# Rescheduling the RMS-norm square sums and the previous half's output transposes, copies and stores inside the half pipeline

A Trainium2 kernel in raw Bass, reviewed for correctness before it was run.

## The reference

~~~python
import numpy as np
import jax
import jax.numpy as jnp
def _softmax(x, axis=-1):
    return jax.nn.softmax(x, axis=axis)
def _gelu(x):
    return jax.nn.gelu(x, approximate=True)
def _silu(x):
    return jax.nn.silu(x)
def _sigmoid(x):
    return jax.nn.sigmoid(x)
def _layernorm(x, axis=-1, eps=1e-05):
    m = jnp.mean(x, axis=axis, keepdims=True)
    v = jnp.var(x, axis=axis, keepdims=True)
    return (x - m) / jnp.sqrt(v + eps)
def _scatter_add(tgt, idx, src, axis=0):
    return tgt.at[idx].add(src)
def _segment_sum(src, seg, n):
    return jax.ops.segment_sum(src, seg, n)
kernel_name = 'mk_adaln_ffn_d2_seqx_r2_8f540e'
def setup_inputs(seed: int=0):
    np.random.seed(seed)
    _w = jnp.asarray
    def _rec_inputs():
        import jax
        import jax.numpy as jnp
        _rk = jax.random.key(seed)
        x = -0.000125 + 0.9999 * jax.random.normal(jax.random.fold_in(_rk, 1), (4, 1024, 1024), jnp.float32)
        _lenS = 1024 - jax.random.randint(jax.random.fold_in(_rk, 7), (4,), 0, max(1, 1024 // 4) + 1, jnp.int32)
        _lenS2 = 1024 - jax.random.randint(jax.random.fold_in(_rk, 8), (4,), 0, max(1, 1024 // 4) + 1, jnp.int32)
        fside_BxSxS_0 = -1.52775e-05 + 0.999936 * jax.random.normal(jax.random.fold_in(_rk, 11), (4, 1024, 1024), jnp.float32)
        cond_512 = -5.03954e-05 + 1.00559 * jax.random.normal(jax.random.fold_in(_rk, 12), (4, 256), jnp.float32)
        return (x, fside_BxSxS_0, cond_512)
    x, fside_BxSxS_0, cond_512 = _rec_inputs()
    def _L0_cond_setup():
        import jax, jax.numpy as jnp
        from jax import lax
        import numpy as np
        B, T, C, TD = (8, 1024, 1024, 256)
        def _bi_wkv(r, k, v, w, u, time_emb):
            tf = jax.nn.sigmoid(jnp.sum(time_emb, axis=-1))[:, None, None]
            decay = jnp.exp(-jnp.exp(w.astype(jnp.float32)))[None, :] * (0.5 + 0.5 * tf[:, :, 0])
            kf = k.astype(jnp.float32)
            vf = v.astype(jnp.float32)
            ek = jnp.exp(jnp.minimum(kf, 30.0))
            ekv = ek * vf
            def step(carry, x):
                a, b = carry
                ekv_t, ek_t = x
                a = a * decay + ekv_t
                b = b * decay + ek_t
                return ((a, b), (a, b))
            ekv_t = jnp.swapaxes(ekv, 0, 1)
            ek_t = jnp.swapaxes(ek, 0, 1)
            init = (jnp.zeros_like(decay), jnp.zeros_like(decay))
            _, (nf, df) = lax.scan(step, init, (ekv_t, ek_t))
            _, (nb, db) = lax.scan(step, init, (ekv_t, ek_t), reverse=True)
            nf = jnp.swapaxes(nf, 0, 1)
            df = jnp.swapaxes(df, 0, 1)
            nb = jnp.swapaxes(nb, 0, 1)
            db = jnp.swapaxes(db, 0, 1)
            euk = jnp.exp(jnp.minimum(u.astype(jnp.float32)[None, None, :] + kf, 30.0))
            num = nf + nb - ekv + euk * vf
            den = df + db - ek + euk
            base = jax.nn.sigmoid(r.astype(jnp.float32)) * (num / jnp.maximum(den, 1e-08))
            out = base * (0.8 + 0.2 * tf)
            return out.astype(r.dtype)
        key = jax.random.key(seed)
        ks = jax.random.split(key, 6)
        return {'r': jax.random.normal(ks[0], (B, T, C), dtype=jnp.float32), 'k': jax.random.normal(ks[1], (B, T, C), dtype=jnp.float32), 'v': jax.random.normal(ks[2], (B, T, C), dtype=jnp.float32), 'w': jax.random.normal(ks[3], (C,), dtype=jnp.float32), 'u': jax.random.normal(ks[4], (C,), dtype=jnp.float32), 'time_emb': jax.random.normal(ks[5], (B, TD), dtype=jnp.float32)}
    _L0_cond_all = _L0_cond_setup()
    _L0_cond_in = {k: v for k, v in _L0_cond_all.items() if k in ('w', 'u')}
    del _L0_cond_all
    def _L0_ffn_setup():
        import jax, jax.numpy as jnp
        import numpy as np
        key = jax.random.key(seed)
        k1, k2, k3, k4 = jax.random.split(key, 4)
        B, S, D_IN, D_OUT = (4, 2048, 1024, 1024)
        x = jax.random.normal(k1, (B, S, D_IN), dtype=jnp.float32)
        weight = jax.random.normal(k2, (D_OUT, D_IN), dtype=jnp.float32) * 0.02
        scale_weight = jax.random.uniform(k3, (D_OUT,), dtype=jnp.float32, minval=0.5, maxval=1.5)
        bias = jax.random.normal(k4, (D_OUT,), dtype=jnp.float32) * 0.02
        return {'x': x, 'weight': weight, 'scale_weight': scale_weight, 'bias': bias}
    _L0_ffn_all = _L0_ffn_setup()
    _L0_ffn_in = {k: v for k, v in _L0_ffn_all.items() if k in ('weight', 'scale_weight', 'bias')}
    del _L0_ffn_all
    def _L1_cond_setup():
        import jax, jax.numpy as jnp
        from jax import lax
        import numpy as np
        B, T, C, TD = (8, 1024, 1024, 256)
        def _bi_wkv(r, k, v, w, u, time_emb):
            tf = jax.nn.sigmoid(jnp.sum(time_emb, axis=-1))[:, None, None]
            decay = jnp.exp(-jnp.exp(w.astype(jnp.float32)))[None, :] * (0.5 + 0.5 * tf[:, :, 0])
            kf = k.astype(jnp.float32)
            vf = v.astype(jnp.float32)
            ek = jnp.exp(jnp.minimum(kf, 30.0))
            ekv = ek * vf
            def step(carry, x):
                a, b = carry
                ekv_t, ek_t = x
                a = a * decay + ekv_t
                b = b * decay + ek_t
                return ((a, b), (a, b))
            ekv_t = jnp.swapaxes(ekv, 0, 1)
            ek_t = jnp.swapaxes(ek, 0, 1)
            init = (jnp.zeros_like(decay), jnp.zeros_like(decay))
            _, (nf, df) = lax.scan(step, init, (ekv_t, ek_t))
            _, (nb, db) = lax.scan(step, init, (ekv_t, ek_t), reverse=True)
            nf = jnp.swapaxes(nf, 0, 1)
            df = jnp.swapaxes(df, 0, 1)
            nb = jnp.swapaxes(nb, 0, 1)
            db = jnp.swapaxes(db, 0, 1)
            euk = jnp.exp(jnp.minimum(u.astype(jnp.float32)[None, None, :] + kf, 30.0))
            num = nf + nb - ekv + euk * vf
            den = df + db - ek + euk
            base = jax.nn.sigmoid(r.astype(jnp.float32)) * (num / jnp.maximum(den, 1e-08))
            out = base * (0.8 + 0.2 * tf)
            return out.astype(r.dtype)
        key = jax.random.key(seed)
        ks = jax.random.split(key, 6)
        return {'r': jax.random.normal(ks[0], (B, T, C), dtype=jnp.float32), 'k': jax.random.normal(ks[1], (B, T, C), dtype=jnp.float32), 'v': jax.random.normal(ks[2], (B, T, C), dtype=jnp.float32), 'w': jax.random.normal(ks[3], (C,), dtype=jnp.float32), 'u': jax.random.normal(ks[4], (C,), dtype=jnp.float32), 'time_emb': jax.random.normal(ks[5], (B, TD), dtype=jnp.float32)}
    _L1_cond_all = _L1_cond_setup()
    _L1_cond_in = {k: v for k, v in _L1_cond_all.items() if k in ('w', 'u')}
    del _L1_cond_all
    def _L1_ffn_setup():
        import jax, jax.numpy as jnp
        import numpy as np
        from jax import lax
        H = 1024
        I = 512
        E = 32
        K = 4
        SH_I = 1024
        EPS = 1e-06
        def _rmsnorm(x, w, eps=EPS):
            var = jnp.mean(jnp.square(x.astype(jnp.float32)), axis=-1, keepdims=True)
            return (x * lax.rsqrt(var + eps)).astype(x.dtype) * w
        key = jax.random.key(seed)
        ks = jax.random.split(key, 8)
        s = lambda d: 1.0 / np.sqrt(d)
        return {'x': jax.random.normal(ks[0], (2, 1024, H), jnp.float32), 'norm_w': jnp.ones((H,), jnp.float32), 'router_w': jax.random.normal(ks[1], (E, H), jnp.float32) * s(H), 'w1': jax.random.normal(ks[2], (E, H, 2 * I), jnp.float32) * s(H), 'w2': jax.random.normal(ks[3], (E, I, H), jnp.float32) * s(I), 'sg': jax.random.normal(ks[4], (H, SH_I), jnp.float32) * s(H), 'su': jax.random.normal(ks[5], (H, SH_I), jnp.float32) * s(H), 'sd': jax.random.normal(ks[6], (SH_I, H), jnp.float32) * s(SH_I)}
    _L1_ffn_all = _L1_ffn_setup()
    _L1_ffn_in = {k: v for k, v in _L1_ffn_all.items() if k in ('norm_w', 'router_w', 'w1', 'w2', 'sg', 'su', 'sd')}
    del _L1_ffn_all
    return {'x': x, 'fside_BxSxS_0': fside_BxSxS_0, 'cond_512': cond_512, 'L0_cond_w': _L0_cond_in['w'], 'L0_cond_u': _L0_cond_in['u'], 'L0_ffn_weight': _L0_ffn_in['weight'], 'L0_ffn_scale_weight': _L0_ffn_in['scale_weight'], 'L0_ffn_bias': _L0_ffn_in['bias'], 'L1_cond_w': _L1_cond_in['w'], 'L1_cond_u': _L1_cond_in['u'], 'L1_ffn_norm_w': _L1_ffn_in['norm_w'], 'L1_ffn_router_w': _L1_ffn_in['router_w'], 'L1_ffn_w1': _L1_ffn_in['w1'], 'L1_ffn_w2': _L1_ffn_in['w2'], 'L1_ffn_sg': _L1_ffn_in['sg'], 'L1_ffn_su': _L1_ffn_in['su'], 'L1_ffn_sd': _L1_ffn_in['sd']}
def reference(x, fside_BxSxS_0, cond_512, L0_cond_w, L0_cond_u, L0_ffn_weight, L0_ffn_scale_weight, L0_ffn_bias, L1_cond_w, L1_cond_u, L1_ffn_norm_w, L1_ffn_router_w, L1_ffn_w1, L1_ffn_w2, L1_ffn_sg, L1_ffn_su, L1_ffn_sd):
    import jax
    import jax.numpy as jnp
    def _L0_cond_ref(r, k, v, w, u, time_emb):
        import jax, jax.numpy as jnp
        from jax import lax
        import numpy as np
        B, T, C, TD = (8, 1024, 1024, 256)
        def _bi_wkv(r, k, v, w, u, time_emb):
            tf = jax.nn.sigmoid(jnp.sum(time_emb, axis=-1))[:, None, None]
            decay = jnp.exp(-jnp.exp(w.astype(jnp.float32)))[None, :] * (0.5 + 0.5 * tf[:, :, 0])
            kf = k.astype(jnp.float32)
            vf = v.astype(jnp.float32)
            ek = jnp.exp(jnp.minimum(kf, 30.0))
            ekv = ek * vf
            def step(carry, x):
                a, b = carry
                ekv_t, ek_t = x
                a = a * decay + ekv_t
                b = b * decay + ek_t
                return ((a, b), (a, b))
            ekv_t = jnp.swapaxes(ekv, 0, 1)
            ek_t = jnp.swapaxes(ek, 0, 1)
            init = (jnp.zeros_like(decay), jnp.zeros_like(decay))
            _, (nf, df) = lax.scan(step, init, (ekv_t, ek_t))
            _, (nb, db) = lax.scan(step, init, (ekv_t, ek_t), reverse=True)
            nf = jnp.swapaxes(nf, 0, 1)
            df = jnp.swapaxes(df, 0, 1)
            nb = jnp.swapaxes(nb, 0, 1)
            db = jnp.swapaxes(db, 0, 1)
            euk = jnp.exp(jnp.minimum(u.astype(jnp.float32)[None, None, :] + kf, 30.0))
            num = nf + nb - ekv + euk * vf
            den = df + db - ek + euk
            base = jax.nn.sigmoid(r.astype(jnp.float32)) * (num / jnp.maximum(den, 1e-08))
            out = base * (0.8 + 0.2 * tf)
            return out.astype(r.dtype)
        return _bi_wkv(r, k, v, w, u, time_emb)
    def _L0_ffn_ref(x, weight, scale_weight, bias):
        import jax, jax.numpy as jnp
        import numpy as np
        w = weight * scale_weight[:, None]
        out = jnp.einsum('bsi,oi->bso', x, w) + bias
        return out
    def _L1_cond_ref(r, k, v, w, u, time_emb):
        import jax, jax.numpy as jnp
        from jax import lax
        import numpy as np
        B, T, C, TD = (8, 1024, 1024, 256)
        def _bi_wkv(r, k, v, w, u, time_emb):
            tf = jax.nn.sigmoid(jnp.sum(time_emb, axis=-1))[:, None, None]
            decay = jnp.exp(-jnp.exp(w.astype(jnp.float32)))[None, :] * (0.5 + 0.5 * tf[:, :, 0])
            kf = k.astype(jnp.float32)
            vf = v.astype(jnp.float32)
            ek = jnp.exp(jnp.minimum(kf, 30.0))
            ekv = ek * vf
            def step(carry, x):
                a, b = carry
                ekv_t, ek_t = x
                a = a * decay + ekv_t
                b = b * decay + ek_t
                return ((a, b), (a, b))
            ekv_t = jnp.swapaxes(ekv, 0, 1)
            ek_t = jnp.swapaxes(ek, 0, 1)
            init = (jnp.zeros_like(decay), jnp.zeros_like(decay))
            _, (nf, df) = lax.scan(step, init, (ekv_t, ek_t))
            _, (nb, db) = lax.scan(step, init, (ekv_t, ek_t), reverse=True)
            nf = jnp.swapaxes(nf, 0, 1)
            df = jnp.swapaxes(df, 0, 1)
            nb = jnp.swapaxes(nb, 0, 1)
            db = jnp.swapaxes(db, 0, 1)
            euk = jnp.exp(jnp.minimum(u.astype(jnp.float32)[None, None, :] + kf, 30.0))
            num = nf + nb - ekv + euk * vf
            den = df + db - ek + euk
            base = jax.nn.sigmoid(r.astype(jnp.float32)) * (num / jnp.maximum(den, 1e-08))
            out = base * (0.8 + 0.2 * tf)
            return out.astype(r.dtype)
        return _bi_wkv(r, k, v, w, u, time_emb)
    def _L1_ffn_ref(x, norm_w, router_w, w1, w2, sg, su, sd):
        import jax, jax.numpy as jnp
        import numpy as np
        from jax import lax
        H = 1024
        I = 512
        E = 32
        K = 4
        SH_I = 1024
        EPS = 1e-06
        def _rmsnorm(x, w, eps=EPS):
            var = jnp.mean(jnp.square(x.astype(jnp.float32)), axis=-1, keepdims=True)
            return (x * lax.rsqrt(var + eps)).astype(x.dtype) * w
        B, S, _ = x.shape
        residual = x
        h = _rmsnorm(x, norm_w)
        flat = h.reshape(-1, H)
        T = flat.shape[0]
        logits = flat.astype(jnp.float32) @ router_w.T
        scores = jax.nn.softmax(logits, axis=-1)
        topk_w, topk_ids = lax.top_k(scores, K)
        topk_w = topk_w / jnp.sum(topk_w, axis=-1, keepdims=True)
        ids = topk_ids.reshape(-1)
        sort_idx = jnp.argsort(ids)
        tok_idx = sort_idx // K
        xs = jnp.take(flat, tok_idx, axis=0)
        group_sizes = jnp.bincount(ids, length=E).astype(jnp.int32)
        gu = lax.ragged_dot(xs, w1, group_sizes)
        g, u = jnp.split(gu, 2, axis=-1)
        act = jax.nn.silu(g) * u
        ys = lax.ragged_dot(act, w2, group_sizes)
        y = jnp.zeros((T * K, H), ys.dtype).at[sort_idx].set(ys)
        routed = jnp.sum(y.reshape(T, K, H) * topk_w[..., None].astype(ys.dtype), axis=1)
        shared = jax.nn.silu(flat @ sg) * (flat @ su) @ sd
        out = residual + (routed + shared).reshape(B, S, H)
        return out
    x = x + _L0_ffn_ref(_L0_cond_ref(x, fside_BxSxS_0, fside_BxSxS_0, L0_cond_w, L0_cond_u, cond_512), L0_ffn_weight, L0_ffn_scale_weight, L0_ffn_bias)
    x = x + _L1_ffn_ref(_L1_cond_ref(x, fside_BxSxS_0, fside_BxSxS_0, L1_cond_w, L1_cond_u, cond_512), L1_ffn_norm_w, L1_ffn_router_w, L1_ffn_w1, L1_ffn_w2, L1_ffn_sg, L1_ffn_su, L1_ffn_sd)
    return x
_drawn_inputs = setup_inputs
def setup_inputs(seed=0):
    import zlib
    import numpy as np
    out = dict(_drawn_inputs(seed))
    spreads = {'L1_ffn_norm_w': (1.0, 0.2)}
    factors = {}
    for name, (base, spread) in spreads.items():
        noise = np.random.default_rng([zlib.crc32(name.encode()), seed]).standard_normal(out[name].shape)
        drawn = base * np.exp(spread * noise) if base else spread * noise
        out[name] = jnp.asarray(drawn.astype(out[name].dtype))
    for name, factor in factors.items():
        out[name] = (out[name] * factor).astype(out[name].dtype)
    return out
~~~

## The kernel before

This version passed the check below.

Parts that the change does not touch are left out, as marked.

~~~python
import concourse.bass as bass
from concourse import mybir
from contextlib import ExitStack
import numpy as np
BATCH, SEQ, CH, COND = 4, 1024, 1024, 256
EXPERTS, TOPK, INNER = 32, 4, 512
SHARED = 1024
P = 128
CB = CH // P
TOK = BATCH * SEQ
TT = TOK // P
BLOCKS = BATCH * CB
HALF = SEQ // 2
HT = HALF // P
HALVES = TOK // HALF
PIECE = CB * P
FILLS_PER_UNIT = 8
UNITS_PER_HALF = BLOCKS // HALVES
STEPS = FILLS_PER_UNIT * UNITS_PER_HALF
ROUTED_TILES = TOK * TOPK // P + EXPERTS
SLOT_TILES = ROUTED_TILES + 2
PUT_FILLS = 2
PUTS = 4
GROUPS = 6
GC = CB * 2 * INNER // 4
HC = GC // 2
PIECES = 10
SLOTS = 4
AHEAD = SLOTS - 1
def step_l(o):
    return 0 if o == 0 else 2 * o - 1
def step_d(o):
    return 2 * o + 2 if o < CB - 1 else 2 * CB - 1
def step_g(j):
    return 2 * CB + 2 * j
L_AT = {step_l(o): o for o in range(CB)}
FIRST_RANK = 2 * CB + 5
D_AT = {step_d(o): o for o in range(CB)}
def adaln_moe(nc, x_t, side_t, cond, w_all, u_all, lin_sb, norm_w, router_t, shared_w, expert_w, out):
    f32, f32r, bf16 = mybir.dt.float32, mybir.dt.float32r, mybir.dt.bfloat16
    i32, u32 = mybir.dt.int32, mybir.dt.uint32
    ALU, ACT, AX = mybir.AluOpType, mybir.ActivationFunctionType, mybir.AxisListType
    ds = bass.ds
    ratio_dram = nc.dram_tensor("ratio_dram", (BLOCKS * P, SEQ), f32).ap()
    gated_dram = nc.dram_tensor("gated_dram", (BLOCKS * P, SEQ), f32).ap()
    rows_dram = nc.dram_tensor("rows_dram", (TOK + P, CH), f32).ap()
    slots_dram = nc.dram_tensor("slots_dram", (SLOT_TILES * P, 4), i32).ap()
    split_dram = nc.dram_tensor("split_dram", (STEPS * 2 * P, PIECE), i32).ap()
    ctx = ExitStack()
    with ctx:
        def sb(name, cols, dt=f32):
            return ctx.enter_context(nc.sbuf_tensor(name, [P, cols], dt))
        def sem(name):
            return ctx.enter_context(nc.semaphore(name))
        OP = CB * HALF
        with nc.sbuf_tensor("plain", [P, 6 * OP + 2 * SLOTS * PIECE], f32) as plain:
            plain = plain[:, :]
        halves = sb("halves", 6 * OP + 2 * SLOTS * PIECE, f32r)
        chi, clo, zhi, zlo, ahi_s, alo_s = (halves[:, i * OP:(i + 1) * OP] for i in range(6))
        piece = [[halves[:, 6 * OP + (2 * i + j) * PIECE:6 * OP + (2 * i + j + 1) * PIECE] for j in range(2)]
                 for i in range(SLOTS)]
        piece_in = [[plain[:, 6 * OP + (2 * i + j) * PIECE:6 * OP + (2 * i + j + 1) * PIECE] for j in range(2)]
                    for i in range(SLOTS)]
        raw_w = [plain[:, 2 * OP + m * PIECE:2 * OP + (m + 1) * PIECE] for m in range(4)]
        split_w = [halves[:, 4 * OP + 2 * m * PIECE:4 * OP + 2 * (m + 1) * PIECE] for m in range(4)]
        split_part = lambda m, part: split_w[m].rearrange("p (j w c) -> p w j c", j=2, w=2)[:, part]
        C1 = [plain[:, 2 * OP + o * HALF:2 * OP + (o + 1) * HALF] for o in range(CB)]
        ZROWS = plain[:, 0:OP].rearrange("p (t c) -> p t c", t=HT)
        EW = GROUPS * GC
        whi, wlo = halves[:, 0:EW], halves[:, EW:2 * EW]
        xhi, xlo = halves[:, 2 * EW:2 * EW + 1024], halves[:, 2 * EW + 1024:2 * EW + 2048]
        ahi, alo = halves[:, 2 * EW + 2048:2 * EW + 2560], halves[:, 2 * EW + 2560:2 * EW + 3072]
        SCAN = 8 * SEQ
        part0 = SCAN + OP
        work = sb("work", part0 + 11 * HALF)
        K, X, EK, EKV, W, F, G, N = (work[:, i * SEQ:(i + 1) * SEQ] for i in range(8))
        RES = work[:, SCAN:part0]
        neg_ident = RES[:, 0:P]
        Z0, Z1, SQ, RS, OV, R, SG, XL0, XL1, RL0, RL1 = (work[:, part0 + i * HALF:part0 + (i + 1) * HALF] for i in range(11))
        XL, RL, Z, T = [XL0, XL1], [RL0, RL1], [Z0, Z1], SQ
# ... lines 81 to 87 left out
        RESET, LG, CAND, INCL = K, X, EK, plain[:, OP:OP + SEQ]
        HOT = [EKV, W, F, G]
# ... lines 90 to 94 left out
        GT = SLOT_TILES
# ... lines 96 to 118 left out
        ps = [ctx.enter_context(nc.psum_tensor(f"ps{i}", [P, 1024], f32)) for i in range(4)]
        bank = lambda i: ps[i // 2][:, (i % 2) * 512:(i % 2) * 512 + 512]
        Z_BANK, OUT_BANK, SUM_BANK, LOGIT_BANK = (bank(i) for i in range(4, 8))
# ... lines 122 to 136 left out
        ONE_AHEAD = (
# ... lines 138 to 143 left out
        put_sem = [sem(f"put_out{i}") for i in range(PUTS)]
        puts_before = lambda q: 16 if q < PUT_FILLS else 0
        xl_sem = [sem(f"xl_in{i}") for i in range(2)]
        w_in = [sem(f"w_in{q}") for q in range(GROUPS)]
# ... lines 148 to 150 left out
        def wait(eng, name, value):
            if not (isinstance(value, int) and value <= 0):
                eng.wait_ge(s[name], value)
        def arrived(h, k):
            return (h * (STEPS // SLOTS) + (k // SLOTS + 1)) * 16
        def cl_arrived(h, c):
            return (h * CB + (c // 2 + 1)) * 16
        def rl_arrived(h, o):
            return (h * CB + (CB // 2 + o // 2 + 1)) * 16
        def before_all(h):
            return isinstance(h, int) and h < 0
        def final(h, which=HALVES - 1):
            return isinstance(h, int) and h == which
        def number(step, first):
            return L_AT[step] if first and step < 2 * CB else step - CB
        def products(h, first):
            return [(i, number(i, first)) for i in range(STEPS) if not (first and i in D_AT)]
        def x_added(h, o, first):
            return h * STEPS + (number(step_l(o), first) + 1)
        def summed(h, o):
            return (h + 1) * STEPS + ((o if final(h) else step_d(o)) - CB + 1)
        def scaled_gate(h, j):
            return h * STEPS + (CB + 2 * j + 1)
        PREP = 2 + 3 * BATCH
        def half_rows(h, o):
            return ds((h // 2 * CB + o) * P, P), ds(h % 2 * HALF, HALF)
        def parts(q):
            n = HC if q < 4 else GC
            return [slice(at, at + n) for at in range(q * GC, (q + 1) * GC, n)]
        def expert_loop(eng, opening, head, tile, close):
            eng.wait_ge(s["gains_set"], 1)
# ... lines 182 to 187 left out
            with eng.Fori(1, EXPERTS) as e:
                first = eng.value_load(cuts[0:1, ds(e - 1, 1)], min_val=0, max_val=ROUTED_TILES - 2) + 2
                end = eng.value_load(cuts[0:1, ds(e, 1)], min_val=1, max_val=ROUTED_TILES - 2) + 2
                head(first, e)
                with eng.If(first + 1 < end):
                    with eng.Fori(first + 1, end) as g:
                        tile(g, e)
            close(eng.value_load(cuts[0:1, EXPERTS - 1:EXPERTS], min_val=1, max_val=ROUTED_TILES - 2) + 1)
        def with_halves(eng, unit, fill, tail, alone, weights=lambda: None):
# ... lines 197 to 199 left out
            def last_alone(i):
                fill(-1, STEPS - FILLS_PER_UNIT + i, first=False, prev=False, next_=True)
                alone(last, i)
                if i == FILLS_PER_UNIT - 1:
                    weights()
            unit(last, last_alone)
            for q in range(UNITS_PER_HALF):
                unit(2 * UNITS_PER_HALF + q, lambda i: fill(0, q * FILLS_PER_UNIT + i, first=True, prev=False, next_=True))
            with eng.Fori(1, HALVES - 2) as h:
                for q in range(UNITS_PER_HALF):
                    unit(h * UNITS_PER_HALF + (2 * UNITS_PER_HALF + q),
                         lambda i: fill(h, q * FILLS_PER_UNIT + i, first=False, prev=True, next_=True))
            for h in range(HALVES - 2, HALVES):
                for i in range(STEPS):
                    fill(h, i, first=False, prev=True, next_=h < HALVES - 1)
            tail()
        @block.sync
        def _(sp):
# ... lines 218 to 231 left out
                sp.wait_ge(s["gated"], u + 1)
                sp.dma_start(X, x_t[ds(u % BLOCKS * P, P), :]).then_inc(s["x_in"], 16)
            def load_piece(h, k, step):
                for j in range(2):
                    wait(sp, "chunk" if j == 0 else "product", h * STEPS + (k - SLOTS + 1))
                    sp.dma_start(piece[k % SLOTS][j].bitcast(i32), split_dram[(2 * step + j) * P:(2 * step + j + 1) * P, :])\
                        .then_inc(piece_sem[k % SLOTS][j], 16)
            first_half = [(k, i) for i, k in products(0, True)]
            def next_piece(h, k, first, next_):
                ahead = k + AHEAD
                if ahead < STEPS - CB:
                    load_piece(h, ahead, dict(first_half)[ahead] if first else ahead + CB)
                else:
                    load_piece(h, ahead, ahead - (STEPS - CB) if next_ else step_d(ahead - (STEPS - CB)))
            def load_cl(h, c):
                rows, cols = half_rows(h, c)
                if c < 2:
                    wait(sp, "c1", (h - 1) * CB + (CB - 2 + c + 1))
                else:
                    wait(sp, "c_lo", h * CB + (c - 1))
                sp.wait_ge(s["gated_out"], ((h // 2) * CB + (c + 1)) * 16 + 1)
                sp.dma_start(RL[c % 2], gated_dram[rows, cols]).then_inc(rl_sem[c % 2], 16)
            def load_rl(h, o):
                rows, cols = half_rows(h, o)
                if o < 2:
                    sp.wait_ge(s["c_lo"], h * CB + (CB - 2 + o + 1))
                else:
                    sp.wait_ge(s["c1"], h * CB + (o - 1))
                if o == 0:
                    sp.wait_ge(s["ratio_out"], (h // 2 + 1) * CB * 16 + 1)
                sp.dma_start(RL[o % 2], ratio_dram[rows, cols]).then_inc(rl_sem[o % 2], 16)
            def load_xl(h, o):
                rows, cols = half_rows(h, o)
                wait(sp, "res", h * CB + (o - 1))
                sp.dma_start(XL[o % 2], x_t[rows, cols]).then_inc(xl_sem[o % 2], 16)
            def fill(h, i, first, prev, next_):
                if not before_all(h) and any(i == a for a, _ in products(h, first)):
                    next_piece(h, number(i, first), first, next_)
                if not before_all(h):
                    for o in range(CB):
                        if i == step_l(o):
                            load_xl(h, o)
                        if i == step_l(o):
                            load_rl(h, o)
                        if prev and i == step_d(o) + 3:
                            store_out(h - 1, o)
                    if i == 2 * CB + 2:
                        store_rows(h)
                if final(h, HALVES - 2) and i == 2:
                    store_zeros()
                if next_:
                    for c in range(CB):
                        if i == STEPS - CB + max(c - 1, 0):
                            load_cl(h + 1, c)
            def store_rows(h):
                sp.wait_ge(s["z_copy"], h * CB + CB)
                sp.dma_start(rows_dram[ds(h * HALF, HALF), :].rearrange("(t p) c -> p t c", p=P), ZROWS).then_inc(s["z_out"], 16)
            def store_zeros():
                sp.wait_ge(s["zero_set"], 1)
                sp.dma_start(rows_dram[TOK:TOK + P, :], K).then_inc(s["zero_out"], 16)
            def store_out(h, o):
                sp.wait_ge(s["o_copy"], h * CB + (o + 2))
                to = out[ds(h * HALF, HALF), o * P:(o + 1) * P].rearrange("(t p) c -> p t c", p=P)
                sp.dma_start(to, RS.rearrange("p (t c) -> p t c", c=P)).then_inc(s["o_out"], 16)
            def unit(u, fill):
                fill(0)
                fill(1)
                fill(2)
                fill(3)
                sp.wait_ge(s["gated"], u + 2)
                sp.dma_start(gated_dram[ds(u * P, P), :], N).then_inc(s["gated_out"], 16)
                load_x(u + 1)
                fill(4)
                fill(5)
                load_side(u + 1)
                fill(6)
                fill(7)
                sp.wait_ge(s["ratio"], u + 2)
                sp.dma_start(ratio_dram[ds(u * P, P), :], N).then_inc(s["ratio_out"], 16)
            def tail():
                for o in range(CB):
                    if o + AHEAD < CB:
                        load_piece(HALVES, o + AHEAD - CB, step_d(o + AHEAD))
                    if o:
                        store_out(HALVES - 1, o - 1)
                store_out(HALVES - 1, CB - 1)
            def load_raw(u, m):
                sp.wait_ge(s["split_pe"], u * 4 + (m + 1))
                sp.dma_start(raw_w[m], shared_w[ds((u * 4 + m) * P, P), :]).then_inc(raw_sem[m], 16)
            def alone(u, i):
                if isinstance(u, int):
                    return
                if i == 4:
                    load_raw(u + 1, 0)
# ... lines 326 to 340 left out
            def load_weights(j):
                for q in range(GROUPS):
                    sp.wait_ge(s["w_lo"], (j - 1) * PIECES + (2 * q + 3 if q < 4 else q + 6))
                    sp.dma_start(stage[:, q * GC:(q + 1) * GC],
                                 expert_w[ds((j * GROUPS + q) * P, P), :]).then_inc(w_in[q], 16)
# ... lines 346 to 357 left out
        def _(pool):
# ... lines 359 to 387 left out
            def put_entries(t, par):
                idx, val = put_idx[:, par * TOPK:(par + 1) * TOPK], put_val[:, par * TOPK * 4:(par + 1) * TOPK * 4]
                done_before = t * (16 * TOPK) + puts_before(par)
                if not isinstance(done_before, int) or done_before:
                    pool.wait_ge(put_sem[par], done_before)
                t = t * PUTS + par
# ... lines 394 to 400 left out
            def empty_slots():
# ... lines 402 to 409 left out
                for q in range(PUT_FILLS):
                    n = SLOT_TILES // PUT_FILLS
                    pool.dma_start(slots_dram[q * n * P:(q + 1) * n * P, :].rearrange("(t p) w -> p t w", p=P),
                                   slots[:, 4 * q * n:4 * (q + 1) * n].rearrange("p (t w) -> p t w", w=4))\
                        .then_inc(put_sem[q], 16)
            def fill(h, i, first, prev, next_):
                if final(h) and i == FIRST_RANK + 1:
                    empty_slots()
                if final(h, HALVES - 2) and i == 2:
                    pool.wait_ge(s["zero_set"], 1)
                    pool.dma_start(out[TOK:TOK + P, :], K).then_inc(s["y_out"], 16)
            fill(HALVES - 2, 2, first=False, prev=True, next_=True)
            fill(HALVES - 1, FIRST_RANK + 1, first=False, prev=True, next_=False)
            pool.wait_ge(s["entry_ready"], 1)
            for q in range(PUT_FILLS):
# ... lines 425 to 448 left out
        def _(sc):
# ... lines 450 to 464 left out
            def unit(u, fill):
# ... lines 466 to 474 left out
                def euk(l):
                    if l == 0:
                        sc.wait_ge(s["ratio"], u + 1)
                    else:
                        sc.wait_ge(s["gated_raw"], u + 1)
                    apart(sc)
                    sc.activation(W, K, ACT.Exp, bias=uu[:, ds(u + l * BLOCKS, 1)]).then_inc(s["euk"], 1)
                def inverse(l):
                    sc.wait_ge(s["den"], u * 2 + l + 1)
                    if l == 0:
                        sc.wait_ge(s["ratio_out"], u * 16 + 1)
                    else:
                        sc.wait_ge(s["gated_out"], (u + 1) * 16 + 1)
                    sc.activation(N, F, ACT.Ln).then_inc(s["g_ln"], 1)
# ... lines 489 to 503 left out
                inverse(1)
                fill(7)
                side_exp(u + 1)
            def split_raw_hi(u, m):
                sc.wait_ge(raw_sem[m], (u + 1) * 16)
                sc.wait_ge(split_sem[m], u * 16 + 1)
                sc.activation(split_part(m, 0), raw_w[m].rearrange("p (j c) -> p j c", j=2), ACT.Copy).then_inc(s["split_hi"], 1)
            def split_raw_lo(u, m):
                sc.wait_ge(s["split_pe"], u * 4 + (m + 5))
                sc.activation(split_part(m, 1), ps[m % 2][:, :].rearrange("p (j c) -> p j c", j=2), ACT.Copy)\
                    .then_inc(s["split_lo"], 1)
                sc.wait_ge(s["split_lo"], u * 4 + (m + 3))
                sc.dma_start(split_dram[ds((u * 4 + m) * (2 * P), 2 * P), :].rearrange("(j p) c -> p j c", p=P),
                             split_w[m].bitcast(i32).rearrange("p (j c) -> p j c", j=2)).then_inc(split_sem[m], 16)
            def alone(u, i):
                for m in range(4):
                    if i == 3 * (m // 2):
                        split_raw_hi(u, m)
                for m in range(4):
                    if i == 4 * (m // 2) + 1:
                        split_raw_lo(u, m)
            def silu(h, j):
                k = CB + 2 * j
                sc.wait_ge(s["product"], h * STEPS + (k + 1))
                wait(sc, "read_out", h * STEPS + k)
                sigmoid(SG, bank(k % 4), "silu_steps", h * CB + j, "silu_sig")
            def act_hi(h, j):
                sc.wait_ge(s["read_out"], scaled_gate(h, j) + 1)
                if j == 0:
                    wait(sc, "product", h * STEPS + CB)
                sc.activation(ahi_s[:, j * HALF:(j + 1) * HALF], OV, ACT.Copy).then_inc(s["a_hi_s"], 1)
            def out_copy(h, o):
                sc.wait_ge(s["o_tr"], h * CB + (o + 2))
                sc.wait_ge(s["o_out"], (h * CB + o) * 16 + 1)
                sc.activation(RS, OUT_BANK, ACT.Copy).then_inc(s["o_copy"], 1)
            def rows_copy(h, o):
                sc.wait_ge(s["z_tr"], h * CB + (o + 1))
                sc.activation(ZROWS[:, :, o * P:(o + 1) * P], Z_BANK.rearrange("p (t c) -> p t c", t=HT), ACT.Copy)\
                    .then_inc(s["z_copy"], 1)
            def fill(h, i, first, prev, next_):
                if prev and i == 0:
                    act_hi(h - 1, CB - 1)
                if not before_all(h):
                    for o in range(CB):
                        if prev and i == step_d(o) + 2:
                            out_copy(h - 1, o)
                        if i == step_l(o) + 2:
                            sc.wait_ge(s["c1"], h * CB + (o + 1))
                            wait(sc, "sums", h * CB + o)
                            sc.activation(SQ, C1[o], ACT.Square).then_inc(s["sq"], 1)
                    for o in range(CB):
                        if i == step_l(o) + 1:
                            sc.wait_ge(s["read_out"], x_added(h, o, first))
                            wait(sc, "c1", h * CB + o)
                            sigmoid(SG, XL[o % 2], "sig1_steps", h * CB + o, "sig1", bias=lsb_neg[:, o:o + 1])
                    if i == 2 * CB:
                        sc.wait_ge(s["mean"], h + 1)
                        sc.activation(R, SQ, ACT.Ln).then_inc(s["r_ln"], 1)
                        sc.wait_ge(s["r_ln"], h + 1)
                        sc.activation(R, R, ACT.Exp, scale=-0.5).then_inc(s["r_exp"], 1)
                        for o in range(CB):
                            sc.wait_ge(s["z"], h * CB + (o + 1))
                            sc.wait_ge(s["res"], h * CB + CB)
                            sc.activation(zhi[:, o * HALF:(o + 1) * HALF], Z[o % 2], ACT.Copy).then_inc(s["z_hi"], 1)
                            if o:
                                rows_copy(h, o - 1)
                        rows_copy(h, CB - 1)
                        sc.wait_ge(s["logits"], (h + 1) * CB)
                        sc.wait_ge(s["z_lo"], h * CB + (CB - 1))
                        sc.activation(Z0[0:EXPERTS, :], LOGIT_BANK[0:EXPERTS, :], ACT.Copy).then_inc(s["l_copy"], 1)
                    for j in range(CB):
                        if i == step_g(j) + 1:
                            silu(h, j)
                    for j in range(CB - 1):
                        if i == step_g(j) + 2:
                            act_hi(h, j)
                if next_:
                    for c in range(CB):
                        if i == STEPS - CB + c:
                            sc.wait_ge(rl_sem[c % 2], cl_arrived(h + 1, c))
                            if c == 0 and not before_all(h):
                                sc.wait_ge(s["z_out"], (h + 1) * 16)
                            sc.activation(chi[:, c * HALF:(c + 1) * HALF], RL[c % 2], ACT.Copy).then_inc(s["c_hi"], 1)
                if final(h) and i == FIRST_RANK:
                    sc.wait_ge(s["rt_mask"], 1)
                    sc.activation(tops, tops, ACT.Exp).then_inc(s["rt_act"], 1)
            def tail():
                act_hi(HALVES - 1, CB - 1)
                for o in range(CB):
                    if o:
                        out_copy(HALVES - 1, o - 1)
# ... lines 595 to 613 left out
            def split_weights(j, q, g):
                sc.wait_ge(w_in[q], (j + 1) * 16)
                if g is not None:
                    sc.wait_ge(s["w1_read"] if q < 4 else s["w2_read"],
                               (g - 1) * 4 + (q + 2) if q < 4 else (g - 1) * 2 + (q - 2))
                for part in parts(q):
                    sc.activation(whi[:, part], stage[:, part], ACT.Copy).then_inc(s["w_hi"], 1)
# ... lines 621 to 636 left out
            def tile(g, j):
                if not (isinstance(g, int) and g < 2):
                    weigh(g - 2)
                split_act(g - 1, 0)
# ... lines 641 to 660 left out
        def _(ve):
# ... lines 662 to 694 left out
            def unit(u, fill):
# ... lines 696 to 699 left out
                for l in range(2):
# ... lines 701 to 734 left out
                    ve.scalar_tensor_tensor(N, G, neg_gain[:, ds(u, 1)], W, ALU.mult, ALU.mult)\
                        .then_inc(s["gated_raw"] if l == 0 else s["ratio"], 1)
                    if l == 0:
                        ve.wait_ge(s["gated_raw"], u + 1)
# ... lines 739 to 770 left out
            def rank_early(portion):
                if portion == 0:
# ... lines 773 to 781 left out
                    done(ve.memset(et(RESET)[:, :, 0:1], 0.0))
                elif portion % 2 == 0 and portion // 2 <= TOPK:
                    rank(0, TT - HT, [portion // 2 - 1])
            def rank_end():
# ... lines 786 to 871 left out
            def normalize(h):
# ... lines 873 to 883 left out
                for o in range(CB):
                    if o < 2:
                        wait(ve, "l_tr", h)
                    else:
                        ve.wait_ge(s["z_lo"], h * CB + (o - 1))
                        ve.wait_ge(s["logits"], h * CB + (o - 1))
# ... lines 890 to 892 left out
                split_z_lo(h, CB - 1)
            def fill(h, i, first, prev, next_):
                if prev and i == 0:
                    gated_up(h - 1, CB - 1)
                if prev and i == 1:
                    split_act_lo(h - 1, CB - 1)
                if not before_all(h):
                    for o in range(CB):
                        if i == step_l(o) + 2:
                            ve.wait_ge(s["sig1"], h * CB + (o + 1))
                            ve.wait_ge(rl_sem[o % 2], rl_arrived(h, o))
                            ve.tensor_tensor(C1[o], SG, RL[o % 2], ALU.mult).then_inc(s["c1"], 1)
                        if prev and i == step_d(o) + 1:
                            down(h - 1, o, number(step_d(o), False), h)
                        if i == step_l(o) + 1:
                            k = number(step_l(o), first)
                            await_product(h, k)
                            ve.wait_ge(xl_sem[o % 2], (h * (CB // 2) + (o // 2 + 1)) * 16)
                            ve.scalar_tensor_tensor(XL[o % 2], bank(k % 4), lsb[:, o:o + 1], XL[o % 2], ALU.mult, ALU.add)\
                                .then_inc(s["read_out"], 1)
                    for o in range(CB):
                        part = slice(o * HALF, (o + 1) * HALF)
                        if i == step_d(o) + 1:
                            if prev:
                                ve.wait_ge(s["read_out"], summed(h - 1, o))
                            ve.wait_ge(s["c1"], h * CB + (o + 1))
# ... lines 919 to 931 left out
                if next_:
                    for c in range(CB):
                        if i == STEPS - CB + c:
                            split_c_lo(h + 1, c)
                if final(h, HALVES - 2) and i == 0:
                    ve.wait_ge(s["ek"], BLOCKS + 1)
                    ve.wait_ge(s["x_in"], 16 * (BLOCKS + 1))
                    ve.memset(K, 0.0).then_inc(s["zero_set"], 1)
                if final(h) and i == FIRST_RANK:
                    route()
                if final(h, HALVES - 2) and i >= FIRST_RANK:
                    rank_early(i - FIRST_RANK)
            def tail():
# ... lines 945 to 954 left out
            def split_weights(j, q):
                for i, part in enumerate(parts(q)):
                    ve.wait_ge(s["w_hi"], j * PIECES + (2 * q + i + 1 if q < 4 else q + 5))
                    ve.tensor_tensor(wlo[:, part], stage[:, part], whi[:, part].bitcast(f32), ALU.subtract).then_inc(s["w_lo"], 1)
            def gate_up(g, a):
# ... lines 960 to 974 left out
            def tile(g, j):
                if not (isinstance(g, int) and g < 2):
                    weigh(g - 2)
                split_act(g - 1, 0)
# ... lines 979 to 1001 left out
        def _(pe):
# ... lines 1003 to 1015 left out
            def product(h, k, hi, lo, ready, at):
                wait(pe, "read_out", h * STEPS + (k - 3))
                for j in range(2):
                    pe.wait_ge(piece_sem[k % SLOTS][j], arrived(h, k))
                    chunk = piece[k % SLOTS][j]
                    for c in range(CB // 2 * j, CB // 2 * (j + 1)):
# ... lines 1022 to 1026 left out
                        for w, op in ((w_hi, hi), (w_hi, lo), (w_lo, hi)):
                            last = pe.matmul(bank(k % 4), w, op[:, part],
                                             start=(c == 0 and w is w_hi and op is hi), stop=(c == CB - 1 and w is w_lo))
                    last.then_inc(s["chunk" if j == 0 else "product"], 1)
            def square_sums(h, o):
                pe.wait_ge(s["sq"], h * CB + (o + 1))
                if o == 0:
                    wait(pe, "mean", h)
                pe.matmul(SUM_BANK, ones[:, :], SQ, start=(o == 0), stop=(o == CB - 1)).then_inc(s["sums"], 1)
            def by_token(h, o):
                pe.wait_ge(s["z"], h * CB + (o + 1))
                wait(pe, "z_copy", h * CB + o)
                if o == 0:
                    wait(pe, "l_acc", h)
                    wait(pe, "l_copy", h)
                for t in range(HT):
                    last = pe.transpose(Z_BANK[:, t * P:(t + 1) * P], Z[o % 2][:, t * P:(t + 1) * P], ident[:, :])
                last.then_inc(s["z_tr"], 1)
                pe.matmul(LOGIT_BANK[0:EXPERTS, :], rw[:, o * EXPERTS:(o + 1) * EXPERTS], Z[o % 2], start=(o == 0), stop=(o == CB - 1))\
                    .then_inc(s["logits"], 1)
            def logits_by_token(h):
                pe.wait_ge(s["l_copy"], h + 1)
                pe.wait_ge(s["z_copy"], h * CB + CB)
                for t in range(HT):
                    last = pe.transpose(Z_BANK[:, t * P:(t + 1) * P], Z0[:, t * P:(t + 1) * P], ident[:, :])
                last.then_inc(s["l_tr"], 1)
            def out_by_token(h, o):
                pe.wait_ge(s["read_out"], summed(h, o))
                pe.wait_ge(s["o_copy"], h * CB + (o + 1))
                for t in range(HT):
                    last = pe.transpose(OUT_BANK[:, t * P:(t + 1) * P], OV[:, t * P:(t + 1) * P], ident[:, :])
                last.then_inc(s["o_tr"], 1)
            def count_chosen(before_each):
                if before_each:
                    pe.wait_ge(s["cnt_copy"], 1)
                else:
                    pe.wait_ge(s["rt_mask"], 2)
                for h in range(2):
                    last = pe.matmul(ps_cnt[:, h * 512:h * 512 + 512], (before if before_each else allb)[:, :],
                                     chosen[:, h * 512:h * 512 + 512], start=True, stop=True)
                last.then_inc(s["rt_pe"], 1)
            def half(h, first):
                ks = dict(products(h, first))
                for i in range(STEPS):
                    if i in ks:
                        if i >= 2 * CB:
                            product(h, ks[i], zhi, zlo, "z_lo" if i == 2 * CB else None, h * CB)
                        elif i in L_AT:
                            product(h, ks[i], chi, clo, "c_lo" if i == 0 else None, h * CB)
                        else:
                            product(h, ks[i], ahi_s, alo_s, "a_lo_s" if D_AT[i] == 0 else None, (h - 1) * CB)
                    for o in range(CB):
                        if i == step_l(o) + 2:
                            square_sums(h, o)
                        if not first and i == step_d(o) + 1:
                            out_by_token(h - 1, o)
                    if i == 2 * CB - 1:
                        for o in range(CB):
                            by_token(h, o)
                    if i == 2 * CB:
                        logits_by_token(h)
                    if final(h) and i == FIRST_RANK:
                        count_chosen(False)
                        count_chosen(True)
            half(0, True)
            with pe.Fori(1, HALVES - 1) as h:
                half(h, False)
            half(HALVES - 1, False)
            for o in range(CB):
                product(HALVES, o - CB, ahi_s, alo_s, "a_lo_s" if o == 0 else None, (HALVES - 1) * CB)
                if o:
                    out_by_token(HALVES - 1, o - 1)
            out_by_token(HALVES - 1, CB - 1)
            def transpose_x(g):
                pe.wait_ge(s["rows_in"], (g + 1) * 16)
                pe.wait_ge(s["x_lo"], g + 1)
                for c in range(CB):
                    last = pe.transpose(ps_xt[:, c * P:(c + 1) * P], hx[:, c * P:(c + 1) * P], ident[:, :])
                last.then_inc(s["x_tr"], 1)
            def transpose_act(g, a):
                pe.wait_ge(s["act_done"], g * 2 + a + 2)
                wait(pe, "a_lo", (g - 1) * 2 + a + 1)
                for i in range(2):
                    at = a * 256 + i * P
                    last = pe.transpose(ps_at[a][:, i * P:(i + 1) * P], act[:, at:at + P], ident[:, :])
                last.then_inc(s["a_tr"], 1)
            def first_product(j, q):
                a, kh = q // 2, q % 2
                for k in range(4):
                    if k % 2 == 0:
                        pe.wait_ge(s["w_lo"], j * PIECES + (2 * q + k // 2 + 2))
                    xk = kh * 4 + k
                    rhs = slice(q * GC + k * 512, q * GC + k * 512 + 512)
                    for xp, wp in ((xhi, whi), (xhi, wlo), (xlo, whi)):
                        last = pe.matmul(ps_h[:, a * 512:a * 512 + 512], xp[:, xk * P:(xk + 1) * P], wp[:, rhs],
                                         start=(xk == 0 and xp is xhi and wp is whi), stop=(xk == 7 and xp is xlo))
                last.then_inc(s["w1_read"], 1)
            def second_product(g, j):
                pe.wait_ge(s["y_lo"], g + 1)
                pe.wait_ge(s["y_hi"], g + 1)
                for q in range(2):
                    pe.wait_ge(s["w_lo"], j * PIECES + (q + 10))
                    pe.wait_ge(s["a_lo"], g * 2 + q + 1)
                    for k in range(2):
                        for ap_, wp in ((ahi, whi), (ahi, wlo), (alo, whi)):
                            for h in range(2):
                                rhs = (4 + q) * GC + k * 1024 + h * 512
                                last = pe.matmul(ps_y[:, h * 512:h * 512 + 512], ap_[:, (q * 2 + k) * P:(q * 2 + k + 1) * P],
                                                 wp[:, rhs:rhs + 512], start=(q == 0 and k == 0 and ap_ is ahi and wp is whi),
                                                 stop=(q == 1 and k == 1 and ap_ is alo))
                    last.then_inc(s["w2_read"], 1)
            def opening(g):
# ... lines 1139 to 1165 left out
def kernel(x, fside_BxSxS_0, cond_512, L0_cond_w, L0_cond_u, L0_ffn_weight, L0_ffn_scale_weight, L0_ffn_bias,
# ... lines 1167 to 1178 left out
    for o in range(CB):
        steps[step_l(o)], steps[step_d(o)], steps[step_g(o)], steps[step_g(o) + 1] = lin[o], down[o], gate[o], up[o]
    shared_w = np.stack([steps[i] for i in range(STEPS)]).reshape(STEPS * P, PIECE)
    expert_w = np.concatenate([w1, w2], 1).reshape(-1, GC)
    arrays = {
# ... lines 1184 to 1187 left out
        "u_all": np.concatenate([np.tile(by_partition(u), (1, BATCH)) for u in (L0_cond_u, L1_cond_u)], 1),
# ... lines 1189 to 1196 left out
    ins = [nc.dram_tensor(k, v.shape, mybir.dt.from_np(v.dtype), kind="ExternalInput").ap() for k, v in arrays.items()]
    out = nc.dram_tensor("out", (TOK + P, CH), mybir.dt.float32, kind="ExternalOutput").ap()
    adaln_moe(nc, *ins, out)
    r = run_bass_kernel_spmd(nc, [arrays], core_ids=[0])
    return r.results[0]["out"][:TOK].reshape(BATCH, SEQ, CH)
~~~

## The change

The change gives the squaring of the conditioned activations its own schedule, `square_step`, one step later than before, so that ScalarE and TensorE no longer arrive right behind VectorE's `c1`. The transposes, PSUM copies and stores of the previous half's output each move one step later too, so each stage finds its input ready. The last blocks keep their earlier slots where normalization follows at once: the last square stays at step 15, and the last two transposes stay at `step_d(o) + 1`. Arithmetic, buffers and semaphore values stay as they were.

~~~diff
--- before.py
+++ after.py
@@ -28,8 +28,10 @@
 SLOTS = 4
 AHEAD = SLOTS - 1
 def step_l(o):
     return 0 if o == 0 else 2 * o - 1
+def square_step(o):
+    return step_l(o) + 3 if o < CB - 1 else 2 * CB - 1
 def step_d(o):
     return 2 * o + 2 if o < CB - 1 else 2 * CB - 1
 def step_g(j):
     return 2 * CB + 2 * j
@@ -272,9 +274,9 @@
                         if i == step_l(o):
                             load_xl(h, o)
                         if i == step_l(o):
                             load_rl(h, o)
-                        if prev and i == step_d(o) + 3:
+                        if prev and i == step_d(o) + 4:
                             store_out(h - 1, o)
                     if i == 2 * CB + 2:
                         store_rows(h)
                 if final(h, HALVES - 2) and i == 2:
@@ -544,11 +546,11 @@
                 if prev and i == 0:
                     act_hi(h - 1, CB - 1)
                 if not before_all(h):
                     for o in range(CB):
-                        if prev and i == step_d(o) + 2:
+                        if prev and i == step_d(o) + 3:
                             out_copy(h - 1, o)
-                        if i == step_l(o) + 2:
+                        if i == square_step(o):
                             sc.wait_ge(s["c1"], h * CB + (o + 1))
                             wait(sc, "sums", h * CB + o)
                             sc.activation(SQ, C1[o], ACT.Square).then_inc(s["sq"], 1)
                     for o in range(CB):
@@ -1075,11 +1077,11 @@
                             product(h, ks[i], chi, clo, "c_lo" if i == 0 else None, h * CB)
                         else:
                             product(h, ks[i], ahi_s, alo_s, "a_lo_s" if D_AT[i] == 0 else None, (h - 1) * CB)
                     for o in range(CB):
-                        if i == step_l(o) + 2:
+                        if i == square_step(o):
                             square_sums(h, o)
-                        if not first and i == step_d(o) + 1:
+                        if not first and i == step_d(o) + (2 if o < CB - 2 else 1):
                             out_by_token(h - 1, o)
                     if i == 2 * CB - 1:
                         for o in range(CB):
                             by_token(h, o)
~~~

## The check

The check is the build for the chip, then a run in the instruction-level simulator with its race detector on. The run must end, and the outputs must be finite and agree with the reference within bounds. The ways it can end:

A. it passes
B. a data race: two accesses to the same memory (SBUF, PSUM or DRAM) that nothing orders, a PSUM bank conflict among them
C. a semaphore race: a wait that different increments can meet, or an increment or clear that is not ordered with a wait and can change what the wait sees
D. deadlock or hang: instructions wait on each other for ever, whether the build finds the cycle, the simulator stops, or the run times out
E. NaN or inf turns up in an output or on the way
F. wrong values: finite, but they differ from the reference by more than the check allows
G. a read of memory that was never written or still holds another tile's data, or an access out of bounds
H. the build refuses the kernel: no space, an operand or instruction that the hardware rules do not allow, or a check of the builder such as low-precision accumulation
I. the chip stops the program with an error

## The review, before the run

With CB = 8 and STEPS = 32, the schedule is as follows.
- `step_l` = 0,1,3,5,7,9,11,13 and `step_d` = 2,4,6,8,10,12,14,15.
- Squares move from 2,3,5,…,13,15 to 3,4,6,8,10,12,14,15.
- `out_by_token` moves to 4,6,8,10,12,14,15,16.
- `out_copy` moves to 5,7,…,17,18.
- `store_out` moves to 6,8,…,18,19.

No wait value or increment changes, and every index still occurs once per half below step 32. Only the order inside each engine can break.

**OV.** VectorE's `down(o+1)` overwrites what `out_by_token(o)` reads. For o < 6 the transposes now follow the product of step `step_d(o+1)`, so that product no longer implies they are done. An explicit `o_tr` wait is needed, and `down` itself is not shown. The tail already issues `product(HALVES, o - CB, …)` before `out_by_token(HALVES-1, o-1)`. `out_copy` waits `o_tr` at `h * CB + (o + 2)`, so the semaphore starts one ahead, as an OV writer's wait would need. An explicit wait is therefore very likely.

**SQ.** Square(o) waits `c1` o+1 and `sums` o, and `square_sums` waits `sq`. C1[o] shares memory with zhi. The zhi writes come at step 16 on the same ScalarE, after `mean`, which follows all eight squares. Safe.

**SUM_BANK.** Its accumulation order 0..7 is unchanged, and `mean` guards the first matmul. Safe.

**OUT_BANK and RS.** The chain `o_tr` → `o_copy` → `o_out` is intact, with one store in flight. In the final half `count_chosen` at step 21 may reuse PSUM. It follows `rt_mask` and so VectorE's step 21, after silu(1) at ScalarE step 19, which is past out_copy(7) at 18. Safe.

**Deadlock, steps 4–14.**
- PE step 2o+2 runs its product, then out_by_token(o-1), then square_sums(o).
- The transpose needs down(o-1) at VectorE 2o+1 and out_copy(o-2) at ScalarE 2o+1.
- That copy needs store_out(o-3) at SP 2o, which needs ScalarE 2o-1.
- The square needs c1(o) at VectorE 2o+1 and sums(o-1) at PE 2o (PE 3 for o = 1).
- Everything points backwards. SP's `next_piece` precedes the store in each step and runs three pieces ahead, so it closes no loop.

**Step 15.** PE's out_by_token(6) waits for out_copy(5), now first in ScalarE step 15, which needs SP 14. VectorE's step 15 needs sig1(7) from ScalarE 14, load_rl(7) from SP 13, and the product and o_tr(5) from PE 14. down(7) at VectorE 16 needs o_tr(6), issued before the `by_token` calls that wait for z. At `+2` this transpose would sit behind `by_token` and deadlock; the exception avoids that.

**Step 16, the least trusted place.** PE's out_by_token(7) waits `o_copy` for out_copy(6), now at ScalarE step 17, and stands before `logits_by_token`.
- ScalarE step 16 needs PE step 15 (`logits`, `z_tr`) plus `mean`, `res`, `z` and `z_lo`, so it finishes and reaches 17.
- out_copy(6) then needs o_tr(6) from PE 15 and store_out(5) at SP 16, both reachable.
- VectorE's read of the logits is hidden. If it sat in VectorE step 16, and ScalarE's unit work between fills 0 and 1 waited for later VectorE work, there would be a cycle. At step 17 or later there is none.

**Unit interleaving.** ScalarE local fill 5 now needs SP local fill 4, behind `gated`. Fill 7 needs SP fill 6, behind `load_side(u + 1)`. `gated` needs `inverse(0)`, which by symmetry with `inverse(1)` before `fill(7)` should precede fill 5. K's readers should finish without ScalarE's fill 7. Both are plausible, though hidden.

**Steps 17–19.** out_copy(7) at ScalarE 18 waits for store_out(6) at SP 18, which waits for ScalarE 17 and PE's product 17. store_out(7) at SP 19 waits for ScalarE 18. No cycle.

**First half and tail.** The first half has no D products or output stages, and its squares follow c1. The tail is untouched. Numerics, shapes and dtypes do not change.

A 78%, B 6%, C 1%, D 12%, E 0.5%, F 1%, G 0.5%, H 0.5%, I 0.5%

Forecast: A

## The result

The version passed the check. It also gave the right result on a Trainium2 chip.

## An earlier try

An earlier version of this change deadlocked:

~~~text
DeadlockException: Deadlock detected!
simulate(): machine quiescent with 7 timeline(s) still parked — deadlock:
  core 0 I-1606: parked on SemWait { wait: SyncWait { sync_type: semaphore, id: 198, ant_name: Some("zero_set"), wait_mode: sem_ge_imm, wait_value: Some(1), wait_reg: None }, receive_overhead_ns: 8 }
  core 0 I-2960: parked on SemWait { wait: SyncWait { sync_type: semaphore, id: 151, ant_name: Some("mean"), wait_mode: sem_ge_reg, wait_value: None, wait_reg: Some("Activation_tmp_2957") }, receive_overhead_ns: 8 }
  core 0 I-2962: parked on DeviceAcquire { device: Engine { engine: Activation, component: WAIT_STAGE }, role: OTHER, parts: DeviceParts { mask: 65535, mode: 0 } }
  core 0 I-2964: parked on DeviceAcquire { device: Engine { engine: Activation, component: WAIT_STAGE }, role: OTHER, parts: DeviceParts { mask: 65535, mode: 0 } }
  core 0 I-5165: parked on SemWait { wait: SyncWait { sync_type: semaphore, id: 163, ant_name: Some("o_tr"), wait_mode: sem_ge_reg, wait_value: None, wait_reg: Some("DVE_tmp_4773") }, receive_overhead_ns: 11 }
[cut]
~~~

From that version to this one:

~~~diff
--- before.py
+++ after.py
@@ -1074,19 +1074,19 @@
                         if i >= 2 * CB:
                             product(h, ks[i], zhi, zlo, "z_lo" if i == 2 * CB else None, h * CB)
                         elif i in L_AT:
                             product(h, ks[i], chi, clo, "c_lo" if i == 0 else None, h * CB)
                         else:
                             product(h, ks[i], ahi_s, alo_s, "a_lo_s" if D_AT[i] == 0 else None, (h - 1) * CB)
                     for o in range(CB):
                         if i == square_step(o):
                             square_sums(h, o)
-                        if not first and i == step_d(o) + 2:
+                        if not first and i == step_d(o) + (2 if o < CB - 2 else 1):
                             out_by_token(h - 1, o)
                     if i == 2 * CB - 1:
                         for o in range(CB):
                             by_token(h, o)
                     if i == 2 * CB:
                         logits_by_token(h)
                     if final(h) and i == FIRST_RANK:
                         count_chosen(False)
                         count_chosen(True)
~~~

## Which parts matter

Each of these was run through the same check:

- the change without its part at lines 276 to 276 (from `if prev and i == step_d(o) + 3:`) of the kernel before: passed the check
- the change without its part at lines 548 to 550 (from `if prev and i == step_d(o) + 2:`) of the kernel before: passed the check

## Why

The moves shift work inside the SP, ScalarE and TensorE queues; VectorE's queue is untouched. No wait value or increment changed. Safety therefore rests on the explicit semaphores, and on each waiter's partner being reachable in its own queue.

**OUT_BANK transposes around step 15.** This place decides the result, and the earlier try shows it.
- In the passing version TensorE runs `out_by_token(h - 1, 6)` at step 15. It comes in the `for o in range(CB)` loop, ahead of `if i == 2 * CB - 1:` and its `by_token(h, o)` calls.
- The earlier try used `step_d(o) + 2` for every o, so o = 6 fell at step 16, after all eight `by_token` calls of step 15.
- On VectorE, `down(h - 1, 7, …)` is called at `step_d(7) + 1` = 16. The `mean` that ScalarE awaits must come from VectorE: it follows the sums in PSUM, which GpSimd and DMA cannot read and TensorE only writes.
- The trace parks a VectorE instruction on `o_tr` and a ScalarE instruction on `mean`. `mean` is first waited for at ScalarE's step 16, so `out_copy(5)` at its step 15 had already consumed `o_tr` for block 5. The missing increment is therefore very likely block 6's.
- In queue order, VectorE's `o_tr` wait stands before its `mean` and `z`. TensorE's `by_token`, which waits for `z`, stands before its `out_by_token(6)`. VectorE waits for TensorE's transpose, and TensorE waits for VectorE's `z`.
- The `zero_set` waiter is a victim, because VectorE sets it only in half `HALVES - 2`.
- The diff between the two tries is that one PE line, `(2 if o < CB - 2 else 1)`. It removed the deadlock.

**OV.** After the change the transposes of o < 6 follow the product of `step_d(o + 1)`, so that product no longer shows they are done. `down` is not printed, but the trace shows VectorE waiting on `o_tr`. With that wait absent, OV could have been overwritten under TensorE's read (not run).

**OUT_BANK and RS.** TensorE waits `pe.wait_ge(s["o_copy"], h * CB + (o + 1))` before it refills the bank. ScalarE waits `o_tr` and `s["o_out"], (h * CB + o) * 16 + 1` before it refills RS, and SP waits `o_copy` before it stores. The order of o is unchanged, so the counts stay in step.

**SQ, C1 and SUM_BANK.** ScalarE waits `c1` (o + 1) and `sums` (o). TensorE waits `sq` and, for o = 0, `mean`. C1 shares bytes with zhi, and ScalarE writes zhi at step 16, after `mean`, which needs all eight sums. The last square stays at step 15. A uniform +3 would put it at 16, and TensorE's `square_sums(7)` behind `by_token`, with the same kind of cycle by reading (not run).

**Copies and stores.** The change passed with `store_out` at its old `step_d(o) + 3`. It also passed with ScalarE's `out_copy` and squares at their old steps. Neither shift is needed to pass the check while the other stays; leaving out both at once was not run.

**Not settled.** Block 7 moved from step 17 to 16 together with block 6, so whether it also needed the exception is not run. TensorE's own parked line is cut from the trace, and `down`, the call of `normalize` and parts of the unit bodies are not printed.

## On a chip

The chip run gave the right result, so nothing is open for that run; how often it was repeated is not shown. The hand-over of OUT_BANK between TensorE and ScalarE, which the check's race detector also covers, matters on a chip because the Trainium skill's page "PSUM — Partial Sum Buffer" says the hardware does not arbitrate there: overlapping accesses raise an error. Here the `o_tr` and `o_copy` waits in the code order them.

## The review in hindsight

The forecast was right. The deciding step was step 15: "At `+2` this transpose would sit behind `by_token` and deadlock; the exception avoids that." The earlier try deadlocked with exactly that `+2`, and VectorE was parked on `o_tr`.

The inference about `o_tr`, "An explicit wait is therefore very likely", was also borne out: the trace shows a VectorE wait on that semaphore, although its place in `down` is not printed.

The review gave the least trust to step 16, where `out_by_token(7)` stands before `logits_by_token`. The pass shows no cycle there. The review could not settle this by reading, because VectorE's read of the logits and parts of the unit bodies are left out.

One point could have been worked further. The review's schedule lists the last square at step 15 before and after but does not say why it stays: TensorE's matching `square_sums(7)` must also precede `by_token`. That is a gap, and it did not affect the forecast.

## What to carry to other kernels

When a stage is delayed by a fixed number of steps in a software pipeline, check the last few indices separately. One of them can slide past a block in the same in-order queue that waits for a later result, as `out_by_token(6)` slid past `by_token` in the earlier try. For each delayed producer, find its consumer's wait, then ask whether that consumer's engine must get past it before it can release the block now ahead of the producer. An instruction moved later can also lose orderings it had only by its place in the queue, so look for an explicit semaphore on each buffer it reads or writes.
